# A change to a kernel

A Trainium2 kernel in raw Bass. Each change is traced through the code before it is run; then its result is given, and at the end why.

## The inputs

The reference program's inputs, by name, type and shape:

~~~text
x: float32 [32, 56, 128]
ctx_768: float32 [32, 1500, 96]
L0_attn_wq: float32 [128, 128]
L0_attn_wk: float32 [128, 128]
L0_attn_wv: float32 [128, 128]
L0_xattn_Wq: float32 [128, 128]
L0_xattn_bq: float32 [128]
L0_xattn_Wk: float32 [96, 128]
L0_xattn_bk: float32 [128]
L0_xattn_Wv: float32 [96, 128]
L0_xattn_bv: float32 [128]
L0_xattn_Wo: float32 [128, 128]
L0_xattn_bo: float32 [128]
L0_ffn_Wr: float32 [128, 8]
L0_ffn_W1: float32 [8, 128, 512]
L0_ffn_W2: float32 [8, 512, 128]
~~~

## The kernel

This version passes the check below. Parts that the changes do not touch are left out, as marked.

~~~python
import math
from collections import namedtuple
from itertools import islice
from contextlib import ExitStack
import concourse.bass as bass
from concourse import mybir
F32 = mybir.dt.float32
F32R = mybir.dt.float32r
I32 = mybir.dt.int32
ALU = mybir.AluOpType
ACT = mybir.ActivationFunctionType
AX = mybir.AxisListType
B, S, D = 32, 56, 128
NK, DC = 1500, 96
H, DH = 16, 8
NE, FF, TOPK = 8, 512, 2
CAP = max(math.ceil(B * S * TOPK * 1.25 / NE), 1)
EPS, CLAMP = 1e-5, 10000.0
TT = 2 * S
NT = B // 2
QT = 4
NQ = NT // QT
QC = QT * TT
CK = 125
NC = NK // CK
KB = 500
NB = NK // KB
# ... lines 28 to 35 stand in the diff
FIRST_KEYS = (2, 3, 5)
V_SLOTS = (9, 11, 3)
K_SLOTS = (5, 6, 8)
SUM_SLOT, TURN_SLOT = 0, 8
# ... lines 40 to 42 left out
MID_PIECES = {3: (13,), 5: (15, 16), 6: (19,), 8: (0,), 9: (3,), 11: (7,)}
LATE_PIECES = {5: (17,), 8: (1,), 10: (5,), 11: (8,)}
# ... lines 45 to 52 stand in the diff
HQ = H * S
RG = HQ // 128
HG = H // 4
PIECES = RG * NB
SUM = 0
V3, V1 = 3 * DH + 1, DH + 1
VC = 4 * (V3 + V1)
# ... lines 60 to 66 stand in the diff
    def sb(name, shape, dt=F32):
        return stack.enter_context(nc.sbuf_tensor(name, shape, dt))
    def sem(name):
        return stack.enter_context(nc.semaphore(name))
    with stack:
        psum = stack.enter_context(nc.psum_tensor("psum", [128, 8, 512], F32))
        bank = [psum[:, i, :] for i in range(8)]
        ident = sb("ident", [128, 128])
# ... lines 75 to 79 left out
        expert_rows = sb("expert_rows", [128, 128])
        before_rows = sb("before_rows", [128, 128])
        ones = sb("ones", [128, 128])
        minus_half = sb("minus_half", [128, QT])
        index_prio = sb("index_prio", [TT, NE])
        perm = sb("perm", [128, SLOTS, 128])
        w_sb = {n: sb(n + "_sb", [128, 128]) for n in ("wq", "wk", "wv", "xWq", "xWo")}
        qk = sb("qk", [128, 128])
        wvT = sb("wvT", [128, 128])
# ... lines 89 to 95 stand in the diff
        Qt_all = sb("Qt_all", [128, B * S])
        OS_all = sb("OS_all", [128, SLOTS, B * S])
# ... lines 98 to 104 left out
        sum_row = sb("sum_row", [128, 1])
# ... lines 106 to 108 left out
        def at(parts, *shape, place=None):
            n = math.prod(shape)
            o = used[0]
            used[0] += n
            place = whole if place is None else place
            assert used[0] <= place.shape[-1], used[0]
            v = place[0:parts, o:o + n]
            if len(shape) == 2:
                v = v.rearrange("p (a b) -> p a b", b=shape[1])
            elif len(shape) == 3:
                v = v.rearrange("p (a b c) -> p a b c", b=shape[1], c=shape[2])
            return v
        Qs_all = at(DC, HG, B * S)
        start = used[0]
        def quad_buffers(first, second):
            a, b = lambda *shape: at(*shape, place=first), lambda *shape: at(*shape, place=second)
            used[0] = len_of[id(first)]
# ... lines 126 to 132 stand in the diff
        queries_place = arena[:, 0:start]
# ... lines 134 to 165 left out
        m2x_all = at(128, B * RG)
        m_high = at(128, 1)
        m_low = at(128, 1)
        chk_all = at(128, B)
        chk_sum = at(128, 1)
# ... lines 171 to 177 stand in the diff
        V = at(CK, NC, 128)
# ... lines 179 to 197 left out
        y_sum = x2T.rearrange("p (q n) -> p q n", q=NQ)
        pr = at(TT, NT, NE)
        pw = at(TT, NT, NE)
        eq = at(TT, NT, NE)
        hot = at(TT, NT, NE)
        mask = at(TT, NT, NE)
        m1 = at(TT, NT)
        m2 = at(TT, NT)
# ... lines 206 to 220 left out
        zeros = sb("zeros", [128, TT])
# ... lines 222 to 234 left out
        w_ev = sem("w_ev")
        S1 = {n: sem("s1_" + n) for n in (
            "scores_scaled", "queries_split", "x_transposed", "x_copied", "u_made", "u_copied",
            "values_made", "values_copied", "scores_made", "max_subtracted", "exp_done", "weights_done",
            "weights_transposed", "weights_copied", "outputs_made", "residual_added", "variance_ready",
            "rstd_ready", "normed", "normed_transposed", "normed_copied", "queries_made", "queries_copied")}
        S2 = {n: sem("s2_" + n) for n in (
            "context_loaded", "keys_made", "keys_copied",
            "values_made", "values_copied", "queries_spread", "scores_made", "max_ready", "weights_ready",
# ... lines 244 to 263 stand in the diff
        F = {n: sem("f_" + n) for n in (
            "keys_made", "keys_copied", "keys_high", "keys_low",
            "values_made", "values_copied", "queries_spread", "stacked_spread", "max_scores_made",
# ... lines 267 to 273 left out
        def periods(eng, period):
            for b in range(-2, 2):
                period(b, b % 2, b // 2)
            with eng.Fori(1, B // 2 - 2) as i:
                for par in range(2):
# ... lines 279 to 284 stand in the diff
            return bank[0 if n == 0 else (n + 1) % 2]
# ... lines 286 to 289 left out
        def _(sp):
# ... lines 291 to 331 left out
            def experts(P, first):
# ... lines 333 to 343 left out
                sp.wait_ge(S4["gates_final"], 1 + P.base4["gates_final"])
                sp.dma_start(gate_rows.rearrange("e (t n) -> (e t) n", n=TT), Gs).then_inc(gates_out, 16)
                sp.wait_ge(gates_out, 16 * (P.past + 1))
                for e in range(NE):
# ... lines 348 to 368 stand in the diff
            ended = [0]
            def step(ins):
                ended[0] += 1
                ins.then_inc(pool_step, 1)
                pool.wait_ge(pool_step, ended[0])
# ... lines 374 to 380 stand in the diff
                step(g.tensor_copy(perm[:, s, :].rearrange("p (g c) -> p g c", c=32)[:, :, 1 + DH * s:1 + DH * s + DH],
                                   ident[:, 0:96].rearrange("p (g c) -> p g c", c=24)[:, :, DH * s:DH * s + DH]))
# ... lines 383 to 389 stand in the diff
            keep(other_batch[:, S:TT], [[0, S]], -S, 1, fill=NEG)
# ... lines 391 to 428 left out
                g.tensor_tensor(q.rstd, q.ve, minus_half[0:TT], ALU.pow).then_inc(S1["rstd_ready"], 1)
# ... lines 430 to 449 left out
            def power(S_, base, n):
                pool.wait_ge(S_["variance_ready"], n + 1 + base["variance_ready"])
                g.tensor_tensor(quads3[n].rstd, quads3[n].ve, minus_half[0:TT], ALU.pow).then_inc(S_["rstd_ready"], 1)
# ... lines 453 to 465 left out
            def experts(P):
# ... lines 467 to 469 left out
                for n in range(GATED):
# ... lines 471 to 473 left out
                    pool.wait_ge(G_[e % 2], (P.past * (NE // 2) + e // 2 + 1) * 16)
                    pool.wait_ge(S4["result_copied"], n + 1 + P.base4["result_copied"])
# ... lines 476 to 485 stand in the diff
            low_inputs(passes[0], 2)
            power(S3, passes[0].base3, 3)
# ... lines 488 to 500 left out
        def _(act):
# ... lines 502 to 526 left out
            def period(b, par, half):
                for c in range(NC):
# ... lines 529 to 554 left out
                    if c in V_COPIES and has(b, ahead):
# ... lines 556 to 563 left out
                        into = V2[(par + ahead) % 2]
# ... lines 565 to 569 left out
            def projected(P):
                n = NQ - 1
                act.wait_ge(P.S3["projected"], n + 1 + P.base3["projected"])
                act.wait_ge(P.S3["outputs_made"], n - 1 + P.base3["outputs_made"])
                a.activation(yT[n % 2], bank[6][:, 0:QC], ACT.Identity, bias=bo_col[:]).then_inc(P.S3["projected_copied"], 1)
            def normed(P):
                n = NQ - 1
                act.wait_ge(P.S3["normed_transposed"], n + 1 + P.base3["normed_transposed"])
                a.copy(x2T[:, tokens(n)], bank[6][:, 0:QC])
                a.copy(x_hi[:, tokens(n)], bank[6][:, 0:QC]).then_inc(P.S3["normed_copied"], 1)
# ... lines 580 to 603 left out
            with act.If(clamped > 0):
                act.wait_ge(second, 1)
                with act.Fori(0, B) as i:
# ... lines 607 to 612 left out
                    for j in range(G2):
                        act.wait_ge(S2["max_ready"], i * G2 + j + 1 + PRIME)
                        act.wait_ge(S2["weights_transposed"], i * G2 + j + PRIME)
                        a.activation(Pm[:], Sc[:], ACT.Exp, bias=negmax[:], accum_out=rowsum[:]).then_inc(S2["weights_ready"], 1)
# ... lines 617 to 620 left out
                    a.copy(OT[:], bank[7][:, 0:2 * S].rearrange("p (a q) -> p a q", a=2)).then_inc(S2["transposed_copied"], 1)
# ... lines 622 to 627 stand in the diff
            done = [0]
            def tie(base, sem_=dve_step):
                def step(ins):
                    done[0] += 1
                    ins.then_inc(sem_, 1)
                    dve.wait_ge(sem_, base + done[0])
# ... lines 634 to 640 stand in the diff
                    last = v.bn_aggr(q.mv[:, t, :], q.stats[:, t, :])
                step(last)
                v.tensor_scalar(q.ve, q.mv[:, :, 1], EPS, None, ALU.add).then_inc(S_["variance_ready"], 1)
            def scaled(S_, first, n, q, y):
                dve.wait_ge(S_["rstd_ready"], n + 1 + first)
                for t in range(QT):
                    last = v.tensor_scalar(x1_all[:, QT * n + t, :], y[:, t, :], q.mv[:, t, 0:1], q.rstd[:, t:t + 1], ALU.subtract, ALU.mult)
                last.then_inc(S_["normed"], 1)
            def attended1(n):
                q = quads1[n]
# ... lines 651 to 657 stand in the diff
                    dve.wait_ge(P.S3["outputs_made"], n - 1 + P.base3["outputs_made"])
                v.tensor_scalar(yT[n % 2], bank[P_BANK[n]][:, 0:QC], bo_col[:], None, ALU.add).then_inc(P.S3["projected_copied"], 1)
            def attended(P, n):
                y = x1_all[:, tiles(n), :]
# ... lines 662 to 668 stand in the diff
                v.tensor_copy(x_hi[:, tokens(n)], bank[X_BANK[n]][:, 0:QC]).then_inc(P.S3["normed_copied"], 1)
# ... lines 670 to 673 left out
                    dve.wait_ge(dve_step, done[0])
# ... lines 675 to 681 stand in the diff
            dve.wait_ge(consts, 2)
            for n, q in enumerate(quads1):
                dve.wait_ge(S1["scores_made"], n + 1 + PRIME)
                v.scalar_tensor_tensor(q.s, bank[6 + n % 2][0:TT, 0:QC].rearrange("p (t q) -> p t q", t=QT), float(D) ** -0.5,
                                       other_batch[:].unsqueeze(1).to_broadcast([TT, QT, TT]), ALU.mult, ALU.add).then_inc(S1["scores_scaled"], 1)
# ... lines 687 to 724 left out
            def period(b, par, half):
                for c in range(NC):
# ... lines 727 to 738 left out
                        v.tensor_scalar(max_row[:], bank[1][0:RG, 0:128], -1.0, None, ALU.mult).then_inc(F["max_row_ready"], 1)
                    if c in (SUM_SLOT, SUM_SLOT + 1) and has(b, -1):
                        spread = bank[5 if isinstance(b, int) and b == B else 7]
                        if c == SUM_SLOT:
                            dve.wait_ge(F["sums_spread"], b + PRIME)
                            if not isinstance(b, int) or b >= 2:
                                dve.wait_ge(F["outputs_scaled"], b - 1 + PRIME)
                        part = slice((c - SUM_SLOT) * (SLOTS * S // 2), (c - SUM_SLOT + 1) * (SLOTS * S // 2))
                        v.reciprocal(R_sb[:, part], spread[:, part]).then_inc(F["sums_inverted"], 1)
                    if c == 5 and has(b, -1):
                        dve.wait_ge(F["sums_inverted"], 2 * b + PRIME)
# ... lines 750 to 768 stand in the diff
                def low_part(u, k, f):
                    dve.wait_ge(S4["hidden_high"], u * FC + (f + 1) + P.base4["hidden_high"])
                    v.scalar_tensor_tensor(h_lo[k % 2][:, f], bank[f][:, 0:QC], 0.0, h_hi[k % 2][:, f].bitcast(F32), ALU.max, ALU.subtract)\
                     .then_inc(S4["hidden_low"], 1)
# ... lines 773 to 778 left out
                        scaled(P.S3, P.base3["rstd_ready"], NQ - 1, quads3[NQ - 1], x1_all[:, tiles(NQ - 1), :])
# ... lines 780 to 783 left out
                v.tensor_tensor(pr[:], lg, wide(m1), ALU.subtract).then_inc(S4["logits_shifted"], 1)
                dve.wait_ge(S4["exp_done"], 1 + P.base4["exp_done"])
                early = iter(range(LEAD, EARLY))
                def step_and_low(ins):
                    done[0] += 1
                    ins.then_inc(P.step, 1)
# ... lines 790 to 799 stand in the diff
                    step_and_low(v.tensor_tensor(eq[:], eq[:], index_prio[:].unsqueeze(1).to_broadcast([TT, NT, NE]), ALU.mult))
                    step_and_low(v.reduce_max(m2[:], eq[:], AX.X))
                    step_and_low(v.tensor_tensor(hot[:], eq[:], wide(m2), ALU.is_equal))
                    if k == 0:
# ... lines 804 to 810 stand in the diff
                v.tensor_copy(gsel[:], pr[:].rearrange("p t e -> p e t")).then_inc(S4["gates_ready"], 1)
                v.tensor_scalar(signed[:, 0:22, 0], halves[:, 1:23], -1.0, None, ALU.mult)
# ... lines 813 to 817 left out
                rounds = [0]
# ... lines 819 to 848 left out
                step(v.tensor_scalar(fac[:], tot, 0.0, None, ALU.is_ge))
                step(v.tensor_tensor(thr[:], thr[:], fac[:], ALU.mult))
# ... lines 851 to 870 stand in the diff
                    v.tensor_tensor(y_sum[:, n % NQ], y_sum[:, n % NQ], held(n), ALU.add).then_inc(S4["result_added"], 1)
                def gate(n):
                    dve.wait_ge(G_[1], 16 * (NE // 2) * (P.past + 1))
                    dve.wait_ge(S4["result_made"], n + 1 + P.base4["result_made"])
# ... lines 875 to 921 stand in the diff
            with dve.If(clamped > 0):
# ... lines 923 to 965 left out
                dve.wait_ge(S2["outputs_stored"], 2 * B + PRIME)
                v.copy_predicated(OS_all[:].rearrange("p s (b q) -> p (s b) q", q=S), nan_int.unsqueeze(2).to_broadcast([128, SLOTS * B, S]),
                                  OM_all[:].rearrange("p s b -> p (s b)").unsqueeze(2).to_broadcast([128, SLOTS * B, S])).then_inc(S2["nan_fixed"], 1)
                dve.wait_ge(S2["nan_fixed"], 1 + PRIME)
# ... lines 970 to 975 stand in the diff
                    attended(P, n)
                    scaled(P.S3, P.base3["rstd_ready"], n, quads3[n], x1_all[:, tiles(n), :])
# ... lines 978 to 981 left out
        def _(pe):
            t_ = nc.tensor
            mm = t_.matmul
            pe.wait_ge(weights, 16 * 4)
# ... lines 986 to 993 stand in the diff
                pe.wait_ge(X_[n], 16)
# ... lines 995 to 1065 left out
            def sums(b):
                pe.wait_ge(F["outputs_copied"], b + PRIME)
                if has(b, 1):
                    pe.wait_ge(F["values_copied"], b * NB + (NB + 2) + PRIME)
                elif has(b, 0):
# ... lines 1071 to 1079 stand in the diff
                    pe.wait_ge(P.S3["residual_added"], n + P.base3["residual_added"])
                for t in range(QT):
                    last = t_.transpose(bank[T_BANK[n]][0:TT, D * t:D * t + D], yT[n % 2][:, TT * t:TT * t + TT], ident[:])
                last.then_inc(P.S3["outputs_made"], 1)
            def crossed(P, n):
                pe.wait_ge(P.S3["normed"], n + 1 + P.base3["normed"])
                if n:
                    pe.wait_ge(P.S3["normed_copied"], n + P.base3["normed_copied"])
                for t in range(QT):
                    last = t_.transpose(bank[X_BANK[n]][:, TT * t:TT * t + TT], x1_all[:, QT * n + t, :], ident[0:TT, 0:TT])
                last.then_inc(P.S3["normed_transposed"], 1)
            def logits(P, n):
                pe.wait_ge(P.S3["normed_copied"], n + 1 + P.base3["normed_copied"])
                for t in range(QT * n, QT * n + QT):
                    last = mm(bank[7][0:TT, NE * t:NE * t + NE], x2T[:, TT * t:TT * t + TT], Wr_sb[:], start=True, stop=True)
                if n == NQ - 1:
                    last.then_inc(P.S4["logits_made"], 1)
                    mm(bank[6][:, 0:ROUNDS + 1], ones[:], level[:], start=True, stop=True).then_inc(P.S4["level_set"], 1)
            def period(b, par, half):
                for c in range(NC):
# ... lines 1100 to 1109 left out
                                      K_st[0:DC + 1, par, g, c * CK:c * CK + CK], Q_st[:, par, g].rearrange("p h q -> p (h q)"), start=True, stop=True)
                        last.then_inc(F["scores_made"], 1)
# ... lines 1112 to 1139 stand in the diff
                        if n == 0:
                            pe.wait_ge(F["keys_copied"], (b + 3) * NB + PRIME)
                        elif n == 2 and has(b, -1):
                            pe.wait_ge(F["sums_inverted"], 2 * b + PRIME)
# ... lines 1144 to 1161 left out
                    if has(b, 0):
                        for k in OUTPUTS.get(c, ()):
# ... lines 1164 to 1174 left out
                            for m in range(4):
                                last = mm(bank[6][32 * m:32 * m + V1, 3 * S:4 * S], values[:, k, 4 * V3 + V1 * m:4 * V3 + V1 * m + V1],
# ... lines 1177 to 1184 stand in the diff
                    if k % NQ == 0 and f == 0:
                        pe.wait_ge(S4["weights_split"], p[1] + 1 + P.base4["weights_split"])
                    if u < NQ and f == 0:
                        pe.wait_ge(S4["x_split"], u + 1 + P.base4["x_split"])
                    pe.wait_ge(S4["hidden_low"], u * FC + (f - 3) + P.base4["hidden_low"])
# ... lines 1190 to 1206 left out
                rounds = 0
# ... lines 1208 to 1214 stand in the diff
                        if first and u * FC + f == 1:
                            sums(B)
                        if first and u * FC + f == 2:
                            logits(P, 2)
                        if first and u * FC + f == P_AT:
                            pe.wait_ge(F["outputs_scaled"], B + PRIME)
                            project(P, NQ - 1)
                        if first and u * FC + f == T_AT:
                            turned(P, NQ - 1)
                        if first and u * FC + f == X_AT:
# ... lines 1225 to 1231 stand in the diff
                            pe.wait_ge(S4["gates_ready"], 1 + P.base4["gates_ready"])
                            t_.transpose(bank[7][:, 0:TT], gsel[:].rearrange("p e t -> p (e t)"), ident[0:TT, 0:TT]).then_inc(S4["gates_transposed"], 1)
                        while rounds < ROUNDS and low_parts(rounds).stop <= u * FC + f:
                            pe.wait_ge(S4["counted"], rounds + 1 + P.base4["counted"])
                            mm(bank[6][:, rounds:rounds + 1], expert_rows[:], cnt[:, 0:1], start=False, stop=True, skip_group_check=True).then_inc(S4["total_made"], 1)
                            rounds += 1
# ... lines 1238 to 1244 stand in the diff
                for f in range(FC):
                    down(UNITS - 1, UNITS - 1, f, 1)
# ... lines 1247 to 1253 left out
            with pe.If(clamped > 0):
# ... lines 1255 to 1307 left out
                for n in range(NQ):
                    logits(P, n)
# ... lines 1310 to 1315 stand in the diff
    return range(EARLY + r * BETWEEN // ROUNDS, EARLY + (r + 1) * BETWEEN // ROUNDS)
# ... lines 1317 to 1340 left out
~~~

## The check

Each version is built for the chip and then run in the instruction-level simulator with its race detector on. The run must end, and the outputs must be finite and agree with the reference within bounds. A version can fail by a data race, a semaphore race, a deadlock, NaN or inf, wrong values, a read of memory that it has not written, or a refusal by the build. The simulator fills memory that was never written with NaN and refuses most reads of bytes that still belong to an earlier tile.

## Change 1, to the kernel above

~~~diff
--- before.py
+++ after.py
@@ -28,8 +28,9 @@
 G2 = H // 2
 UNITS = NE * NQ
 ROUNDS = 7 + 23 + 2
-LEAD, EARLY, BETWEEN = 11, 22, 44
+LEAD, EARLY, BETWEEN = 11, 26, 44
 KEEP = 24
+ROUTED = EARLY + BETWEEN + 4
 GATED = UNITS - 2
 WEIGHT = 4.0
 ADD_FROM = 20
@@ -45,8 +46,8 @@
 OUTPUTS = {2: (0, 1), 5: (2, 3, 4), 8: (5, 6, 7), 10: (8,), 11: (9, 10, 11)}
 NP = 3
 P_AT, T_AT, X_AT, LOGITS_AT = 3, 5, 9, 11
-P_BANK, T_BANK, X_BANK, Y_BANK = (0, 1, 1, 6), (7, 7, 7, 5), (0, 0, 4, 6), (6, 7, 0, 1)
-FLAG_AT = 24
+P_BANK, T_BANK, X_BANK, Y_BANK = (7, 0, 1, 6), (7, 1, 7, 5), (0, 0, 1, 6), (6, 7, 0, 1)
+FLAG_AT, FLAG_SUM = 80, 104
 SLOTS = 4
 FC = FF // 128
 NEG = -3.0e38
@@ -60,7 +61,7 @@
 PLAIN = 9000.0
 ARENA = 19700
 PRIME = 4
-Quad = namedtuple("Quad", "xq xT u v s e aT nm rs ri y stats mv ve rstd pad")
+Quad = namedtuple("Quad", "xq xT u v s e aT nm rs ri y stats mv ve rstd shift pad")
 Pass = namedtuple("Pass", "S3 S4 base3 base4 past step")
 def decoder_kernel(nc, gate_rows, x1_rows, x, ctx_in, wq, wk, wv, xWq, xbq, xWk, xbk, xWv, xbv, xWo, xbo, Wr, W1, W2, out):
     stack = ExitStack()
@@ -89,7 +90,8 @@
         bq_col = sb("bq_col", [128, 1])
         WkA = sb("WkA", [DC + 1, 128])
         WvA = sb("WvA", [DC + 1, 128])
-        WoP = sb("WoP", [128, SLOTS, 128])
+        WoP = sb("WoP", [128, 2, 128])
+        slot_rows = sb("slot_rows", [128, SLOTS - 1])
         bo_col = sb("bo_col", [128, 1])
         Wr_sb = sb("Wr_sb", [128, NE])
         x1_all = sb("x1_all", [TT, NT, D])
@@ -126,7 +128,7 @@
             big = dict(xq=a(TT, QT, D), xT=a(128, QC), u=a(128, QC), v=a(TT, QT, D), s=a(TT, QT, TT), e=a(TT, QT, TT))
             len_of[id(first)], used[0] = used[0], len_of[id(second)] if second is not first else used[0]
             small = dict(aT=b(TT, QT, TT), nm=b(TT, QT), rs=b(TT, QT), ri=b(TT, QT), y=b(TT, QT, D),
-                         stats=b(TT, QT, 6), mv=b(TT, QT, 2), ve=b(TT, QT), rstd=b(TT, QT), pad=b(1, 1))
+                         stats=b(TT, QT, 6), mv=b(TT, QT, 2), ve=b(TT, QT), rstd=b(TT, QT), shift=None, pad=b(1, 1))
             len_of[id(second)] = used[0]
             return Quad(**big, **small)
         outputs_place = OS_all[:].rearrange("p s n -> p (s n)")
@@ -171,7 +173,7 @@
         bad = at(128, 2)
         yT = [at(128, QC) for _ in range(2)]
         quads3 = [Quad(*[None] * 10, y=None, stats=at(TT, QT, 6), mv=at(TT, QT, 2),
-                       ve=at(TT, QT), rstd=at(TT, QT), pad=at(1, 1)) for _ in range(NQ)]
+                       ve=at(TT, QT), rstd=at(TT, QT), shift=at(TT, QT), pad=at(1, 1)) for _ in range(NQ)]
         used[0] = start
         ctxT = at(DC + 1, NK)
         KT = at(128, NK)
@@ -244,20 +246,19 @@
             "weights_transposed", "weights_copied", "outputs_made", "outputs_masked", "outputs_transposed",
             "transposed_copied", "outputs_placed", "outputs_stored", "nan_rows", "nan_summed", "nan_fixed")}
         S3 = {n: sem("s3_" + n) for n in (
-            "attended", "projected", "projected_copied", "outputs_made", "residual_added", "variance_ready", "rstd_ready", "normed",
+            "attended", "gathered", "projected", "projected_copied", "outputs_made", "residual_added", "variance_ready", "rstd_ready", "normed",
             "normed_transposed", "normed_copied")}
         S4 = {n: sem("s4_" + n) for n in (
             "x_split", "logits_made", "logits_shifted", "exp_done", "gates_ready", "gates_transposed",
             "level_set", "counted", "total_made", "equal_counted", "equal_before_made", "gates_final", "weights_high",
             "weights_split", "hidden_made", "hidden_high", "hidden_low", "result_made", "result_copied",
-            "result_gated", "result_added", "outputs_made", "residual_added", "variance_ready", "rstd_ready",
-            "normed")}
+            "result_gated", "result_added", "outputs_made", "variance_ready", "rstd_ready", "shift_ready", "normed", "last_normed")}
         W_, G_ = [[sem(f"{n}_{p}") for p in range(2)] for n in "wg"]
         gates_out = sem("gates_out")
-        total3 = {n: NQ for n in S3}
+        total3 = dict({n: NQ for n in S3}, gathered=NQ + 1)
         total4 = dict({n: 1 for n in S4}, x_split=NQ, counted=ROUNDS, total_made=ROUNDS, weights_high=NE, weights_split=NE,
                       hidden_made=UNITS * FC, hidden_high=UNITS * FC, hidden_low=UNITS * FC, result_made=UNITS, result_copied=GATED,
-                      result_gated=UNITS, result_added=UNITS, outputs_made=NQ, variance_ready=NQ, rstd_ready=NQ, normed=NQ)
+                      result_gated=UNITS, result_added=UNITS, outputs_made=NQ, variance_ready=NQ, rstd_ready=NQ, shift_ready=NQ, last_normed=1)
         passes = [Pass(S3, S4, {n: PRIME for n in S3}, {n: PRIME for n in S4}, 0, dve_step),
                   Pass(S3, S4, {n: PRIME + t for n, t in total3.items()}, {n: PRIME + t for n, t in total4.items()}, 1, clamp_step)]
         out_done, x1_saved, x1_back, second = sem("out_done"), sem("x1_saved"), sem("x1_back"), sem("second")
@@ -279,6 +280,10 @@
                     period(i * 2 + par, par, i)
             for b in range(B - 4, B + 1):
                 period(b, b % 2, b // 2)
+        def total(n, t):
+            if n == NQ - 1 and t >= QT // 2:
+                return bank[2][0:TT, D * t:D * t + D]
+            return bank[Y_BANK[n]][0:TT, D * t:D * t + D]
         def pieces(c, table):
             return [(2 if n < 9 else 1, n) for n in table.get(c, ())]
         def bank_of(n):
@@ -348,21 +353,25 @@
                     load_gates(e)
                     if e == 1:
                         load_weights(NE - 1)
-                ov = out.rearrange("(n t b) s d -> n (b s) t d", t=QT, b=2)
-                for n in range(NQ):
-                    sp.wait_ge(S4["normed"], n + 1 + P.base4["normed"])
-                    sp.dma_start(ov[n], x1_all[:, tiles(n), :]).then_inc(out_done, 16)
-                sp.wait_ge(out_done, 16 * NQ * (P.past + 1))
             experts(passes[0], True)
             sp.wait_ge(F["flag_ready"], 1 + PRIME)
             clamped = sp.value_load(flag_int[0:1, 0:1], min_val=0, max_val=1)
             with sp.If(clamped > 0):
+                sp.wait_ge(S4["last_normed"], 1 + passes[0].base4["last_normed"])
                 sp.sem_inc(second, 1)
                 sp.dma_start(x1_all[:], x1_rows).then_inc(x1_back, 16)
                 with sp.Fori(0, B) as i:
                     sp.wait_ge(S2["values_made"], i + PRIME)
                     sp.dma_start(ctxT[0:DC, :], ctx_in[bass.ds(i, 1), :, :].rearrange("a d k -> (a d) k")).then_inc(S2["context_loaded"], 16)
                 experts(passes[1], False)
+                sp.wait_ge(S4["last_normed"], 1 + passes[1].base4["last_normed"])
+            ov = out.rearrange("(n t b) s d -> n (b s) t d", t=QT, b=2)
+            for n in range(NQ):
+                sp.wait_ge(S4["normed"], n + 1 + PRIME)
+                if n == NQ - 1:
+                    sp.wait_ge(S4["last_normed"], 1 + PRIME)
+                sp.dma_start(ov[n], x1_all[:, tiles(n), :]).then_inc(out_done, 16)
+            sp.wait_ge(out_done, 16 * NQ)
         @block.gpsimd
         def _(pool):
             g = nc.gpsimd
@@ -374,7 +383,7 @@
             def keep(t, pattern, base, mult, op=ALU.is_ge, fill=0.0):
                 step(g.affine_select(out=t, in_=t, pattern=pattern, compare_op=op, fill=fill, base=base,
                                      channel_multiplier=mult))
-            for t, v in ((ident, 0.0), (perm, 0.0)):
+            for t, v in ((ident, 0.0), (perm, 0.0), (ones, 1.0)):
                 step(g.memset(t[:], v))
             keep(ident[:], [[-1, 128]], 0, 1, ALU.not_equal, 1.0)
             for s in range(SLOTS - 1):
@@ -383,7 +392,7 @@
             g.tensor_copy(perm[:, 3, :].rearrange("p (g c) -> p g c", c=32)[:, :, 1:V1],
                           ident[:, 96:128].rearrange("p (g c) -> p g c", c=DH)).then_inc(consts, 1)
             for t, v in ((other_batch, 0.0), (causal, 1.0), (head_rows, 1.0), (pair_rows, 1.0), (fold_q, 0.0),
-                         (expert_rows, WEIGHT), (before_rows, 1.0), (ones, 1.0), (minus_half, -0.5), (zeros, 0.0),
+                         (expert_rows, WEIGHT), (before_rows, 1.0), (minus_half, -0.5), (zeros, 0.0),
                          (sum_rows, 0.0), (sum_row, 0.0), (level, -WEIGHT * (CAP - 0.5) / 128)):
                 step(g.memset(t[:], v))
             keep(other_batch[:, 0:S], [[0, S]], S - 1, -1, fill=NEG)
@@ -476,10 +485,10 @@
                     g.tensor_tensor(held(n), held(n), gates[e % 2][:, n % NQ], ALU.mult).then_inc(S4["result_gated"], 1)
                 for n in range(NQ):
                     power(S4, P.base4, n)
+            power(S3, passes[0].base3, 0)
+            power(S3, passes[0].base3, 1)
             pool.wait_ge(F["scores_made"], (B - 1) * NC + PRIME)
             split_weights(passes[0], 0)
-            power(S3, passes[0].base3, 0)
-            power(S3, passes[0].base3, 1)
             low_inputs(passes[0], 0)
             low_inputs(passes[0], 1)
             power(S3, passes[0].base3, 2)
@@ -622,6 +631,12 @@
                 projected(passes[1])
                 normed(passes[1])
                 experts(passes[1], False)
+                act.wait_ge(S4["shift_ready"], NQ + passes[1].base4["shift_ready"])
+            for n in range(NQ):
+                act.wait_ge(S4["shift_ready"], n + 1 + PRIME)
+                for t in range(QT // 2 if n == NQ - 1 else 0, QT):
+                    last = a.activation(x1_all[:, QT * n + t, :], total(n, t), ACT.Identity, bias=quads3[n].shift[:, t:t + 1], scale=quads3[n].rstd[:, t:t + 1])
+                last.then_inc(S4["normed"], 1)
         @block.vector
         def _(dve):
             v = nc.vector
@@ -634,7 +649,7 @@
                 return step
             def statistics(S_, q, y, step):
                 for t in range(QT):
-                    last = v.bn_stats(q.stats[:, t, :], y[:, t, :])
+                    last = v.bn_stats(q.stats[:, t, :], y(t))
                 step(last)
                 v.memset(q.pad, 0.0)
                 for t in range(QT):
@@ -651,7 +666,16 @@
                 dve.wait_ge(S1["outputs_made"], n + 1 + PRIME)
                 v.tensor_tensor(q.y, bank[2 + n % 2][0:TT, :].rearrange("p (t d) -> p t d", t=QT), q.xq, ALU.add).then_inc(S1["residual_added"], 1)
                 dve.wait_ge(S1["residual_added"], n + 1 + PRIME)
-                statistics(S1, q, q.y, tie(0))
+                statistics(S1, q, lambda t: q.y[:, t, :], tie(0))
+            def gathered(P, part, where):
+                step = tie(0, P.step)
+                into = OS_all[:, 0, where]
+                if part == 0:
+                    step(v.tensor_scalar(into, into, slot_rows[:, 0:1], None, ALU.mult))
+                elif part == 1:
+                    step(v.scalar_tensor_tensor(into, OS_all[:, 1, where], slot_rows[:, 1:2], into, ALU.mult, ALU.add))
+                else:
+                    v.scalar_tensor_tensor(into, OS_all[:, 2, where], slot_rows[:, 2:3], into, ALU.mult, ALU.add).then_inc(P.S3["gathered"], 1)
             def projected(P, n):
                 dve.wait_ge(P.S3["projected"], n + 1 + P.base3["projected"])
                 if n >= 2:
@@ -662,7 +686,7 @@
                 dve.wait_ge(P.S3["outputs_made"], n + 1 + P.base3["outputs_made"])
                 v.tensor_tensor(y, bank[T_BANK[n]][0:TT, :].rearrange("p (t d) -> p t d", t=QT), y, ALU.add).then_inc(P.S3["residual_added"], 1)
                 dve.wait_ge(P.S3["residual_added"], n + 1 + P.base3["residual_added"])
-                statistics(P.S3, quads3[n], y, tie(0, P.step))
+                statistics(P.S3, quads3[n], lambda t: y[:, t, :], tie(0, P.step))
             def normed(P, n):
                 dve.wait_ge(P.S3["normed_transposed"], n + 1 + P.base3["normed_transposed"])
                 v.tensor_copy(x2T[:, tokens(n)], bank[X_BANK[n]][:, 0:QC])
@@ -675,7 +699,8 @@
             dve.wait_ge(w_ps, 1)
             v.tensor_copy(qk[:], bank[0][:, 0:128]).then_inc(w_ev, 1)
             v.tensor_copy(wvT[:], bank[1][:, 0:128]).then_inc(w_ev, 1)
-            v.tensor_copy(WoP[:], bank[2][:].rearrange("p (s c) -> p s c", s=SLOTS)).then_inc(w_ev, 1)
+            v.tensor_copy(WoP[:], bank[2][:, 0:256].rearrange("p (s c) -> p s c", s=2))
+            v.tensor_copy(slot_rows[:], bank[2][:, 256:256 + SLOTS - 1]).then_inc(w_ev, 1)
             dve.wait_ge(more_weights, 16 * 8)
             step0 = tie(0)
             step0(v.tensor_scalar(bq_col[:], bq_col[:], DH ** -0.5, None, ALU.mult))
@@ -750,19 +775,48 @@
                         v.scalar_tensor_tensor(OS_all[:, :, bass.ds((b - 1) * S, S)], O_sb.rearrange("p (s q) -> p s q", s=SLOTS), 1.0,
                                                R_sb.rearrange("p (s q) -> p s q", s=SLOTS), ALU.mult, ALU.mult, accum_out=chk_all[:, bass.ds(b - 1, 1)]).then_inc(F["outputs_scaled"], 1)
                     taken(b, c, LATE_PIECES)
+                    P, norms = passes[0], passes[0].base3["rstd_ready"]
+                    if isinstance(b, int) and b in (B - 4, B - 3, B - 2) and c in (2, 4, 7):
+                        if c == 2:
+                            dve.wait_ge(F["outputs_scaled"], (b - (B - 4) + 1) * (B // NQ) + PRIME)
+                        gathered(P, (2, 4, 7).index(c), tokens(b - (B - 4)))
+                    if isinstance(b, int) and b == B - 2:
+                        if c == 6:
+                            projected(P, 0)
+                        if c == 8:
+                            dve.wait_ge(x1_saved, 16)
+                            attended(P, 0)
+                        if c == 9:
+                            projected(P, 1)
+                        if c == 10:
+                            scaled(P.S3, norms, 0, quads3[0], x1_all[:, tiles(0), :])
+                        if c == 11:
+                            attended(P, 1)
                     if isinstance(b, int) and b == B - 1:
-                        P = passes[0]
-                        if c in (1, 2, 6):
-                            projected(P, (1, 2, 6).index(c))
-                        if c == 3:
-                            dve.wait_ge(x1_saved, 16)
-                        if c in (3, 4, 9):
-                            attended(P, (3, 4, 9).index(c))
-                        if c in (5, 8, 10):
-                            n = (5, 8, 10).index(c)
-                            scaled(P.S3, P.base3["rstd_ready"], n, quads3[n], x1_all[:, tiles(n), :])
-                        if c in (7, 8, 11):
-                            normed(P, (7, 8, 11).index(c))
+                        if c == 1:
+                            normed(P, 0)
+                            scaled(P.S3, norms, 1, quads3[1], x1_all[:, tiles(1), :])
+                        if c == 2:
+                            projected(P, 2)
+                        if c == 4:
+                            normed(P, 1)
+                        if c == 6:
+                            attended(P, 2)
+                        if c == 7:
+                            dve.wait_ge(F["outputs_scaled"], b + PRIME)
+                            gathered(P, 0, before_last)
+                        if c == 8:
+                            scaled(P.S3, norms, 2, quads3[2], x1_all[:, tiles(2), :])
+                        if c == 9:
+                            gathered(P, 1, before_last)
+                        if c == 10:
+                            gathered(P, 2, before_last)
+                        if c == 11:
+                            normed(P, 2)
+                if isinstance(b, int) and b == B:
+                    dve.wait_ge(F["outputs_scaled"], B + PRIME)
+                    for part in range(SLOTS - 1):
+                        gathered(P, part, last_batch)
             periods(dve, period)
             def experts(P, first):
                 S4, step = P.S4, tie(0, P.step)
@@ -790,10 +844,10 @@
                     for n in islice(early, 1):
                         low_part(n // FC, n // FC, n % FC)
                     dve.wait_ge(P.step, done[0])
-                step(v.reduce_sum(m1[:], pw[:], AX.X))
-                step(v.reciprocal(m2[:], m1[:]))
+                step_and_low(v.reduce_sum(m1[:], pw[:], AX.X))
+                step_and_low(v.reciprocal(m2[:], m1[:]))
                 step(v.tensor_tensor(pr[:], pw[:], wide(m2), ALU.mult))
-                step(v.tensor_copy(pw[:], pr[:]))
+                step_and_low(v.tensor_copy(pw[:], pr[:]))
                 for k in range(TOPK):
                     step_and_low(v.reduce_max(m1[:], pw[:], AX.X))
                     step_and_low(v.tensor_tensor(eq[:], pw[:], wide(m1), ALU.is_equal))
@@ -804,7 +858,7 @@
                         step_and_low(v.tensor_copy(mask[:], hot[:]))
                         step_and_low(v.scalar_tensor_tensor(flat(pw), flat(hot), -2.0, flat(pw), ALU.mult, ALU.add))
                     else:
-                        step_and_low(v.tensor_tensor(mask[:], mask[:], hot[:], ALU.add))
+                        step(v.tensor_tensor(mask[:], mask[:], hot[:], ALU.add))
                 step(v.tensor_tensor(pr[:], pr[:], mask[:], ALU.mult))
                 step(v.scalar_tensor_tensor(flat(pr), flat(mask), 1.0, flat(pr), ALU.subtract, ALU.add))
                 assert not list(early)
@@ -851,20 +905,27 @@
                 tot = count(ALU.is_gt, thr[:])
                 assert rounds[0] == ROUNDS
                 step(v.tensor_scalar(room[:], tot, -1.0 / WEIGHT, 0.5, ALU.mult, ALU.add))
+                late = iter(range(low_parts(ROUNDS - 1).start, ROUTED))
+                def next_low():
+                    for n in islice(late, 1):
+                        low_part(n // FC, n // FC, n % FC)
+                next_low()
                 step(v.tensor_scalar(gtm[:], G[:], thr[:], None, ALU.is_gt))
                 step(v.tensor_scalar(eqm[:], G[:], thr[:], None, ALU.is_equal))
+                next_low()
                 step(v.tensor_tensor_scan(pref[:], eqm[:], zeros[:], 0.0, ALU.add, ALU.add))
                 v.tensor_copy(cnt[:, 1:2], pref[:, TT - 1:TT]).then_inc(S4["equal_counted"], 1)
-                for n in low_parts(ROUNDS - 1):
-                    low_part(n // FC, n // FC, n % FC)
+                next_low()
+                next_low()
                 dve.wait_ge(S4["equal_before_made"], 1 + P.base4["equal_before_made"])
                 step(v.tensor_tensor(room[:], room[:], bank[6][:, ROUNDS:ROUNDS + 1], ALU.subtract))
                 step(v.tensor_scalar(pref[:], pref[:], room[:], None, ALU.is_le))
+                next_low()
                 step(v.tensor_tensor(eqm[:], eqm[:], pref[:], ALU.mult))
                 step(v.tensor_tensor(gtm[:], gtm[:], eqm[:], ALU.add))
+                next_low()
                 v.tensor_tensor(Gs[:], G[:], gtm[:], ALU.mult).then_inc(S4["gates_final"], 1)
-                for n in range(low_parts(ROUNDS - 1).stop, FC * UNITS // 2):
-                    low_part(n // FC, n // FC, n % FC)
+                assert not list(late)
                 def add(n):
                     dve.wait_ge(S4["result_gated"], n + 1 + P.base4["result_gated"])
                     dve.wait_ge(S4["result_added"], n - (NQ - 1) + P.base4["result_added"])
@@ -875,47 +936,64 @@
                     v.tensor_tensor(held(n), bank[4 + n % 2][:, 0:QC], gates[1][:, n % NQ], ALU.mult).then_inc(S4["result_gated"], 1)
                 def due(u):
                     return (u + 1 - ADD_FROM) * GATED // (UNITS - ADD_FROM) if u >= ADD_FROM - 1 else 0
+                def flag(k):
+                    if k == 0:
+                        dve.wait_ge(F["outputs_scaled"], B + PRIME)
+                        dve.wait_ge(F["extremes_kept"], B + PRIME)
+                        step(v.reduce_sum(chk_sum, chk_all, AX.X))
+                    if k == 1:
+                        step(v.reduce_max(m_high, m2x_all, AX.X))
+                    if k == 2:
+                        step(v.tensor_scalar(m2x_all, m2x_all, -1.0, None, ALU.mult))
+                    if k == 3:
+                        step(v.reduce_max(m_low, m2x_all, AX.X))
+                    if k == 4:
+                        step(v.tensor_tensor(bad[:, 0:1], m_high, m_low, ALU.max))
+                    if k == 5:
+                        step(v.tensor_scalar(bad[:, 0:1], bad[:, 0:1], PLAIN, None, ALU.is_ge))
+                    if k == 6:
+                        step(v.tensor_scalar(bad[:, 1:2], chk_sum, 0.0, None, ALU.is_ge))
+                    if k == 7:
+                        step(v.tensor_scalar(bad[:, 1:2], bad[:, 1:2], -1.0, -1.0, ALU.add, ALU.mult))
+                    if k == 8:
+                        step(v.tensor_tensor(bad[:, 1:2], bad[:, 1:2], sum_row[:], ALU.mult))
+                    if k == 9:
+                        v.tensor_tensor(bad[:, 0:1], bad[:, 0:1], bad[:, 1:2], ALU.add).then_inc(F["bad_ready"], 1)
                 for u in range(UNITS // 2, UNITS):
                     waiting = iter(range(due(u - 1), due(u)))
                     for f in range(FC):
-                        if u * FC + f >= low_parts(ROUNDS - 1).stop:
+                        if u * FC + f >= ROUTED:
                             low_part(u, u, f)
+                        if first:
+                            flag(u * FC + f - FLAG_AT)
                         for n in islice(waiting, 1):
                             add(n)
                     assert not list(waiting)
-                    if first and u == FLAG_AT:
-                        dve.wait_ge(F["outputs_scaled"], B + PRIME)
-                        dve.wait_ge(F["extremes_kept"], B + PRIME)
-                        step(v.reduce_sum(chk_sum, chk_all, AX.X))
-                        step(v.reduce_max(m_high, m2x_all, AX.X))
-                        step(v.tensor_scalar(m2x_all, m2x_all, -1.0, None, ALU.mult))
-                        step(v.reduce_max(m_low, m2x_all, AX.X))
-                        step(v.tensor_tensor(bad[:, 0:1], m_high, m_low, ALU.max))
-                        step(v.tensor_scalar(bad[:, 0:1], bad[:, 0:1], PLAIN, None, ALU.is_ge))
-                        step(v.tensor_scalar(bad[:, 1:2], chk_sum, 0.0, None, ALU.is_ge))
-                        step(v.tensor_scalar(bad[:, 1:2], bad[:, 1:2], -1.0, -1.0, ALU.add, ALU.mult))
-                        step(v.tensor_tensor(bad[:, 1:2], bad[:, 1:2], sum_row[:], ALU.mult))
-                        v.tensor_tensor(bad[:, 0:1], bad[:, 0:1], bad[:, 1:2], ALU.add).then_inc(F["bad_ready"], 1)
-                    if first and u == FLAG_AT + 2:
+                    if first and u * FC == FLAG_SUM:
                         dve.wait_ge(F["bad_summed"], 1 + PRIME)
                         v.tensor_scalar(flag_int[:], bank[7][0:1, 0:1], 0.5, None, ALU.is_ge).then_inc(F["flag_ready"], 1)
-                def total(n):
-                    return bank[Y_BANK[n]][0:TT, :].rearrange("p (t d) -> p t d", t=QT)
                 def ended(n):
                     dve.wait_ge(S4["outputs_made"], n + 1 + P.base4["outputs_made"])
-                    statistics(S4, quads3[n], total(n), step)
+                    statistics(S4, quads3[n], lambda t: total(n, t), step)
+                def shifted(n):
+                    dve.wait_ge(S4["rstd_ready"], n + 1 + P.base4["rstd_ready"])
+                    v.scalar_tensor_tensor(quads3[n].shift, quads3[n].mv[:, :, 0], -1.0, quads3[n].rstd, ALU.mult, ALU.mult).then_inc(S4["shift_ready"], 1)
                 ended(0)
                 gate(GATED)
                 add(GATED)
-                ended(1)
-                scaled(S4, P.base4["rstd_ready"], 0, quads3[0], total(0))
                 gate(GATED + 1)
                 add(GATED + 1)
-                scaled(S4, P.base4["rstd_ready"], 1, quads3[1], total(1))
+                ended(1)
+                shifted(0)
                 ended(2)
+                shifted(1)
                 ended(3)
-                for n in range(2, NQ):
-                    scaled(S4, P.base4["rstd_ready"], n, quads3[n], total(n))
+                shifted(2)
+                shifted(3)
+                q = quads3[NQ - 1]
+                for t in range(QT // 2):
+                    last = v.tensor_scalar(x1_all[:, QT * (NQ - 1) + t, :], total(NQ - 1, t), q.mv[:, t, 0:1], q.rstd[:, t:t + 1], ALU.subtract, ALU.mult)
+                last.then_inc(S4["last_normed"], 1)
             experts(passes[0], True)
             dve.wait_ge(F["flag_ready"], 1 + PRIME)
             clamped = dve.value_load(flag_int[0:1, 0:1], min_val=0, max_val=1)
@@ -970,6 +1048,9 @@
                 dve.sem_inc(S3["attended"], 1)
                 dve.wait_ge(x1_back, 16)
                 P = passes[1]
+                for where in (tokens(0), tokens(1), tokens(2), before_last, last_batch):
+                    for part in range(SLOTS - 1):
+                        gathered(P, part, where)
                 for n in range(NQ):
                     if n < NQ - 1:
                         projected(P, n)
@@ -986,8 +1067,11 @@
             pe.wait_ge(consts, 1)
             mm(bank[0][:, 0:128], w_sb["wq"][:], w_sb["wk"][:], start=True, stop=True)
             t_.transpose(bank[1][:, 0:128], w_sb["wv"][:], ident[:])
-            for s in range(SLOTS):
-                last = mm(bank[2][:, 128 * s:128 * s + 128], perm[:, s, :], w_sb["xWo"][:], start=True, stop=True)
+            for s in range(SLOTS - 1):
+                mm(bank[2][:, 0:128], perm[:, s, :], w_sb["xWo"][:], start=(s == 0), stop=(s == SLOTS - 2))
+            mm(bank[2][:, 128:256], perm[:, SLOTS - 1, :], w_sb["xWo"][:], start=True, stop=True)
+            for s in range(SLOTS - 1):
+                last = mm(bank[2][:, 256 + s:257 + s], perm[:, s, :], ones[:, 0:1], start=True, stop=True)
             last.then_inc(w_ps, 1)
             pe.wait_ge(w_ev, 3)
             for n, q in enumerate(quads1):
@@ -1071,9 +1155,9 @@
                     pe.wait_ge(F["values_copied"], (b + 1) * NB + PRIME)
                 mm(bank[7 if has(b, 0) else 5][:, 0:SLOTS * S], sum_rows[:], O_sb, start=True, stop=True).then_inc(F["sums_spread"], 1)
             def project(P, n):
-                for s in range(SLOTS):
-                    last = mm(bank[P_BANK[n]][:, 0:QC], WoP[:, s, :], OS_all[:, s, tokens(n)], start=(s == 0), stop=(s == SLOTS - 1))
-                last.then_inc(P.S3["projected"], 1)
+                pe.wait_ge(P.S3["gathered"], n + 1 + (n == NQ - 1) + P.base3["gathered"])
+                mm(bank[P_BANK[n]][:, 0:QC], WoP[:, 0, :], OS_all[:, 0, tokens(n)], start=True, stop=False)
+                mm(bank[P_BANK[n]][:, 0:QC], WoP[:, 1, :], OS_all[:, SLOTS - 1, tokens(n)], start=False, stop=True).then_inc(P.S3["projected"], 1)
             def turned(P, n):
                 pe.wait_ge(P.S3["projected_copied"], n + 1 + P.base3["projected_copied"])
                 if n:
@@ -1112,28 +1196,34 @@
                     max_scores(b, par, c, EARLY_PIECES)
                     if c == SUM_SLOT and has(b, -1) and has(b, 0):
                         sums(b)
+                    P = passes[0]
+                    if isinstance(b, int) and b == B - 2:
+                        if c == 5:
+                            pe.wait_ge(F["values_copied"], B * NB + PRIME)
+                            project(P, 0)
+                        if c == 7:
+                            turned(P, 0)
+                        if c == 10:
+                            pe.wait_ge(F["max_row_ready"], B + PRIME)
+                            turned(P, 1)
                     if isinstance(b, int) and b == B - 1:
-                        P = passes[0]
-                        if c in (1, 2, 5):
-                            n = (1, 2, 5).index(c)
-                            pe.wait_ge(F["outputs_scaled"], (n + 1) * (B // NQ) + PRIME)
-                            if n == 0:
-                                pe.wait_ge(F["piece_max_taken"], B * PIECES + PRIME)
-                            elif n == 1:
-                                pe.wait_ge(F["max_row_ready"], B + PRIME)
-                            else:
-                                pe.wait_ge(P.S3["projected_copied"], n + P.base3["projected_copied"])
-                            project(P, n)
-                        if c in (3, 4, 8):
-                            if c == 3:
-                                pe.wait_ge(F["sums_inverted"], 2 * b + PRIME)
-                            turned(P, (3, 4, 8).index(c))
-                        if c in (7, 8):
-                            crossed(P, (7, 8).index(c))
+                        if c == 0:
+                            crossed(P, 0)
+                        if c == 1:
+                            pe.wait_ge(P.S3["residual_added"], 2 + P.base3["residual_added"])
+                            project(P, 2)
+                        if c == 3:
+                            crossed(P, 1)
+                        if c == 5:
+                            pe.wait_ge(F["sums_inverted"], 2 * b + PRIME)
+                            turned(P, 2)
+                        if c == 8:
+                            pe.wait_ge(P.S3["residual_added"], NQ - 1 + P.base3["residual_added"])
+                            logits(P, 0)
                         if c == 9:
-                            pe.wait_ge(P.S3["residual_added"], NQ - 1 + P.base3["residual_added"])
-                        if c in (9, 11):
-                            logits(P, (9, 11).index(c))
+                            logits(P, 1)
+                        if c == 11:
+                            crossed(P, 2)
                     ahead = 1 if c == V_SLOTS[2] else 2
                     if c in V_SLOTS and has(b, ahead):
                         n = V_SLOTS.index(c)
@@ -1177,8 +1267,10 @@
                                           weights_[:, (12 + m) * S:(13 + m) * S], start=False, stop=(k == NC - 1), skip_group_check=True)
                             last.then_inc(F["outputs_made"], 1)
                     max_scores(b, par, c, LATE_PIECES)
+                    if isinstance(b, int) and b == B - 2 and c == 8:
+                        pe.wait_ge(F["piece_max_taken"], B * PIECES + PRIME)
+                        project(P, 1)
             periods(pe, period)
-            crossed(passes[0], 2)
             def experts(P, first):
                 S4 = P.S4
                 def up(u, k, f, p):
@@ -1208,7 +1300,7 @@
                 def added(n):
                     pe.wait_ge(S4["result_added"], UNITS - NQ + n + 1 + P.base4["result_added"])
                     for t in range(QT):
-                        last = t_.transpose(bank[Y_BANK[n]][0:TT, D * t:D * t + D], y_sum[:, n, TT * t:TT * t + TT], ident[:])
+                        last = t_.transpose(total(n, t), y_sum[:, n, TT * t:TT * t + TT], ident[:])
                     last.then_inc(S4["outputs_made"], 1)
                 for u in range(UNITS):
                     for f in range(FC):
@@ -1225,7 +1317,7 @@
                             crossed(P, NQ - 1)
                         if first and u * FC + f == LOGITS_AT:
                             logits(P, NQ - 1)
-                        if first and u * FC + f == (FLAG_AT + 2) * FC:
+                        if first and u * FC + f == FLAG_SUM:
                             pe.wait_ge(F["bad_ready"], 1 + PRIME)
                             mm(bank[7][:, 0:1], ones[:], bad[:, 0:1], start=True, stop=True).then_inc(F["bad_summed"], 1)
                         if u * FC + f == EARLY:
@@ -1238,7 +1330,7 @@
                         up(u, u, f, ((u // NQ) % 2, u // NQ))
                         if u:
                             down(u - 1, u - 1, f, ((u - 1) // NQ) % 2)
-                        if rounds == ROUNDS and u * FC + f == low_parts(ROUNDS - 1).stop + 1:
+                        if rounds == ROUNDS and u * FC + f == low_parts(ROUNDS - 1).stop + 2:
                             pe.wait_ge(S4["equal_counted"], 1 + P.base4["equal_counted"])
                             mm(bank[6][:, ROUNDS:ROUNDS + 1], before_rows[:], cnt[:, 1:2], start=True, stop=True).then_inc(S4["equal_before_made"], 1)
                 added(0)
@@ -1310,6 +1402,8 @@
                 experts(P, False)
 def tokens(n):
     return slice(QC * n, QC * n + QC)
+before_last = slice((NQ - 1) * QC, (B - 1) * S)
+last_batch = slice((B - 1) * S, B * S)
 def tiles(n):
     return slice(QT * n, QT * n + QT)
 def low_parts(r):
~~~

### Trace

1. The diff, in order.
 - Constants: EARLY becomes 26; ROUTED = 26+44+4 = 74; P/T/X_BANK are remapped; FLAG_AT = 80, FLAG_SUM = 104.
 - Quad gains `shift`; WoP shrinks to two slots; `slot_rows` [128,3] is new.
 - Semaphores: `gathered` (total 5), `shift_ready` (4) and `last_normed` (1) are added; S4 `residual_added` goes.
 - `total(n, t)` puts half of n=3 in bank 2.
 - SP: output DMAs move after the If.
 - Pool: `ones` is filled earlier, and S3 powers 0 and 1 come before the scores wait.
 - ACT: a final normalisation writes x1_all.
 - DVE: `gathered` is new; projection and norms start in period B-2; routing low parts are respread; the flag is split up.
 - PE: WoP set-up, `project`, the tail schedule and `added` change; `crossed(2)` moves from after the periods to c=11 of B-1.

2. Set-up. Does PE read `ones` before it is filled? The fill is a `step`, and the final perm copy carries `consts`, which PE awaits. The column sums of perm give 0/1 masks. The three perm matmuls accumulate into columns 0:128 and stop before the other groups start; `first_mm` clears bits, not data, as the Trainium skill's PSUM page states. The `w_ev` increment rides on the last of the two DVE copies. Closed.

3. `gathered` counts. n=0,1,2 run in periods 28, 29, 30 with waits of 8, 16, 24 scaled batches; `before_last` (tokens 1344:1736, batches 24 to 30) waits for 31; the last batch waits for 32. That makes five increments. `project(n)` waits 1, 2, 3, then 5. In-place parts 0 and 1 are each followed by a step wait. The second pass also makes five over base PRIME+5. Slots 0 to 2 occupy disjoint rows, so one matrix serves their masked sum. Closed.

4. Routing counts. `early` is range(11, 26), 15 items. Calls: sum, reciprocal and copy are 3, k=0 has 7, k=1 has 5, total 15, so the assert holds. low_parts(31) is 68..69; `late` is 68..73, six items against six `next_low()` calls. PE sends equal_before at index 72, whose up needs 69 low parts; DVE has done 0..71 before it waits. Parts 72 and 73 need up(73), which needs 70. No cycle.

5. Output end. Do ACT and DVE collide on n=3? DVE reads bank 1 (t=0,1) and ACT bank 2 (t=2,3), after `shifted` gave `shift_ready`. PE's write of bank 2 follows result_added 32, which needs the last result, hence every hidden_low. SP awaits both `normed` 4 and `last_normed`. In the second pass SP awaits `last_normed` before reloading x1_all, and ACT waits for shift_ready 4 above its second base. Closed.

6. Banks in B-2. `project(0)` uses bank 7 after all values are copied (`B * NB`). `project(1)` uses bank 0 after `piece_max_taken` reaches B*21. `turned(1)` uses bank 1 after `max_row_ready`, and its `if n:` wait on residual_added 1 frees bank 7 before `sums(B-1)`. The slot where DVE takes the max row is left out, so its place relative to c=11 cannot be confirmed here.

7. Banks in B-1.
 - `crossed(0)`, bank 0: the `normed` 1 wait follows DVE's read of projection 1.
 - `project(2)`, bank 1: residual_added 2 covers attended(1).
 - `crossed(1)`, bank 0: waits normed_copied 1.
 - `turned(2)`, bank 7: waits sums_inverted 62.
 - `logits(0)`, bank 7: waits residual_added 3.
 - `crossed(2)`, bank 1: waits normed 3 and normed_copied 2; projection 2 was read at DVE c=2.
 All the writes are covered.

8. Who next writes bank 1 after `crossed(2)`? DVE reads it at its c=11, `normed(P, 2)`: two copies from `bank[X_BANK[2]]`, now bank 1, previously bank 4. In the experts, `low_part` reads `bank[f]`, so up(0, f=1) writes bank 1 at index 1. Is PE held until normed_copied 3?
 - `logits(P, 2)`, which waits for normed_copied 3, sits at index 2, after up at index 1.
 - In `up` at u=0, f=1 the printed waits are hidden_low at 0+1-3 = -2 over PRIME, already met; weights_split and x_split apply only at f=0.
 - x_split 1 comes from Pool after `low_inputs(0)`, which concerns normed_copied 1.
 - `crossed(2)` itself orders PE only after DVE's c=8.
 With bank 4 the first overwrite was `down(0)` at unit 1 (index 4), after the index 2 wait.

9. Could `sums(B)` at index 1 close it? It waits for outputs_copied B. If DVE made that copy in period B it would follow `normed(2)` in queue order. The copier's line is left out. DVE's sum block waits for outputs_scaled b-1 only there, at c=0, after any such copy in that iteration would already have overwritten O_sb; this points to ACT making the copy. An ACT copy depends on PE's outputs and earlier scaling (batch B-2 scaled at DVE c=5), not on DVE c=11. `elif has(b, 0)` is false at b=B. So no printed increment links the DVE read of bank 1 to PE's write.

10. Is the overlap real? TensorE writing a bank × quadrant that VectorE reads is an error even at different addresses, says the Trainium skill's PSUM page; here even the columns (0:448) coincide. Banks 0 and 7 do not share this hole: bank 0 is covered by `logits(1)`, which waits normed_copied 2.

11. Weighing. Counts, asserts and the output path close, and the max-row place and arena total rest on unprinted lines. The fault met first is the unordered pair on bank 1: PE's up(0,1) against DVE's `normed(2)`. It depends on ACT, not DVE in period B, producing outputs_copied, which the printed wait placement favours. The forecast is a data race in PSUM.

Verdict before the run: it fails with a data race (chance of passing: 36 in 100).

### Result

The version failed with a data race.

~~~text
PsumBankConflict: PSUM bank conflict (core 0): PE WRITE(psum) and the earlier DVE READ(psum) both use PSUM bank 1, partitions 0-31, and nothing orders them: the earlier instruction is DVE instruction #1001 and engine PE is only synchronized with DVE instructions through #997.
Prior Instruction I-3915 : DVE TensorCopy out=[dt.float32r@K_hi_set+896:[[3000, 128], [1, 448]]] in=[dt.float32@psum_set+512:[[4096, 128], [1, 448]]]  update:S[s3_normed_copied]++1
Current Instruction I-8273 :  PE Matmult wait:S[s4_hidden_low]>=2 out=[dt.float32@psum_set+512:[[4096, 128], [1, 448]]] in=[dt.float32r@K_hi_set:[[3000, 128], [1, 448]], dt.float32r@K_st_set+128:[[12000, 128], [1, 128]]] start_tensor_calc=True stop_tensor_calc=False tile_size=(128, 128) tile_position=(0, 0) 
~~~

## Trying a fix

Steps 8 and 9 found it. DVE's read is `normed(P, 2)`: offset 896 is token 2*448, psum offset 512 is bank 1. PE's matmul is `up` at u=0, f=1: 0+1-3+4 gives its `s4_hidden_low` >= 2. A repair can place the `normed_copied` 3 wait before it.

~~~diff
--- before.py
+++ after.py
@@ -1307,5 +1307,5 @@
                         if first and u * FC + f == 1:
                             sums(B)
-                        if first and u * FC + f == 2:
+                        if first and u * FC + f == 1:
                             logits(P, 2)
                         if first and u * FC + f == P_AT:
~~~

`logits(P, 2)` now runs at index 1 before `up`, so PE waits for `normed_copied` 3 before writing bank 1. That increment comes from DVE's c=11 of B-1 and needs only `crossed(P, 2)`, already issued, so no cycle arises. The logits go to bank 7, while `sums(B)` uses bank 5. No count or space changes. The main risk is a later fault hidden by this one, in the routing or the new output end. Chance of passing: 77 in 100.

The patched version passed the check.

The run confirms that the wait for `normed_copied` 3, one index earlier, orders the pair, and that no deadlock follows; it was not run on a chip. The patch cures the fault and keeps the change whole. It gives up any overlap of `up` at index 1 with those DVE copies. "needs only `crossed(P, 2)`" leaves out what DVE runs in order between c=8 and c=11; that no cycle arises there rests on the passing run. A bare wait at index 1 would also serve.

## Why change 1 failed

The rule, from the message and the Trainium skill's PSUM page, is that two engines on one bank and quadrant must be ordered. Before the change `X_BANK` put this tile in bank 4, and the wait in `logits(P, 2)` at index 2 likely came before that bank's first expert use, though `down`'s body is left out.

The results on a chip can be wrong if the two overlap: the page gives `PSUM_COLLISION` and wrong read data, and the data itself may be overwritten. Not run there.

The trace in hindsight. Step 8 decided it, with the wait one index too late. Step 9 rested on a left-out line, guessing from `outputs_scaled` that ACT makes the copy behind `outputs_copied`; the message settles what mattered, that nothing PE waited for reaches DVE #1001, but not which engine copies. Step 8's remark on `down` at index 4 used its unprinted body. Step 6's doubt about the max row is eased, since the patched version keeps those lines and passes; the arena total likewise.

To carry over. When a tile moves to another PSUM bank, find that bank's users before and after it on the other engines, reads and writes alike, and check that each pair on one quadrant is ordered. A wait that stands at a later index of the same loop does not order the earlier access.
